# A change to a kernel

A Trainium2 kernel in raw Bass. Each change is traced through the code before it is run; then its result is given, and at the end why.

## The inputs

The reference program's inputs, by name, type and shape:

~~~text
x: float32 [32, 32, 128]
cond_1024: float32 [32, 128]
L0_cond_Wx: float32 [128, 128]
L0_cond_Wh: float32 [128, 128]
L0_cond_b: float32 [128]
L0_ffn_norm_scale: float32 [128]
L0_ffn_wg: float32 [128, 16]
L0_ffn_bg: float32 [16]
L0_ffn_w1: float32 [16, 128, 256]
L0_ffn_b1: float32 [16, 256]
L0_ffn_w2: float32 [16, 128, 128]
L0_ffn_b2: float32 [16, 128]
~~~

## The kernel

This version passes the check below. Parts that the changes do not touch are left out, as marked.

~~~python
import concourse.bass as bass
from concourse import mybir
from contextlib import ExitStack
def adaln_rnn_moe_kernel(nc, x, cond, wx, wh, b, norm_scale, wg, bg, w1, b1, w2, b2, out):
    F32 = mybir.dt.float32
    F32R = mybir.dt.float32r
    U32 = mybir.dt.uint32
    ALU = mybir.AluOpType
    ACT = mybir.ActivationFunctionType
    AX = mybir.AxisListType
    N, T, D = x.shape
    E, H, I2 = w1.shape
    P = 128
    W = 512
    K = 4
    LIMIT, EPS = 7.0, 1e-05
    TL = P // N
    NT = N * T // P
# ... lines 19 to 37 stand in the diff
    STEP_SLOTS = 2
# ... lines 39 to 46 stand in the diff
            return ctx.enter_context(nc.sbuf_tensor(name, shape, dt))
        def pb(name):
            return ctx.enter_context(nc.psum_tensor(name, [P, W], F32))
        def sem(name):
            return ctx.enter_context(nc.semaphore(name))
        rows = sb("rows", [N + 2, D])
        wx_sb = sb("wx_sb", [D, H])
        wh_sb = sb("wh_sb", [H, H])
        x_sb = sb("x_sb", [N, T, D])
# ... lines 56 to 62 stand in the diff
        ident = sb("ident", [P, P])
        zeros = sb("zeros", [P, P])
        ones = sb("ones", [P, 1])
        neg_half = sb("neg_half", [P, 1])
# ... lines 67 to 85 stand in the diff
        xn_lo = sb("xn_lo", [H, NT * P], F32R)
        meansq = sb("meansq", [P, NT])
        rstd = sb("rstd", [P, NT])
        raw = sb("raw", [P, NT, E])
        logits = sb("logits", [P, NT, E])
        top = sb("top", [P, NT, 8])
        top_i = sb("top_i", [P, NT, 8], U32)
        top_f = sb("top_f", [P, NT, K])
        diff = sb("diff", [P, NT, K])
        expo = sb("expo", [P, NT, K])
        den = sb("den", [P, NT])
        inv = sb("inv", [P, NT])
# ... lines 98 to 117 stand in the diff
        b1_loaded = sem("b1_loaded")
        wg_loaded = sem("wg_loaded")
        bg_loaded = sem("bg_loaded")
        b2_loaded = sem("b2_loaded")
        w1_loaded = [sem(f"w1_loaded{g}") for g in range(NG)]
        w2_loaded = [sem(f"w2_loaded{g}") for g in range(NG)]
        warm_ready = sem("warm_ready")
        ident_ready = sem("ident_ready")
        consts_ready = sem("consts_ready")
# ... lines 127 to 134 stand in the diff
        m_mm = sem("m_mm")
        raw_mm = sem("raw_mm")
        raw_read = sem("raw_read")
        m_read = sem("m_read")
# ... lines 139 to 143 left out
        xn_hi_ready = sem("xn_hi_ready")
        xn_ready = sem("xn_ready")
# ... lines 146 to 161 stand in the diff
        stored = sem("stored")
        dve_chain = sem("dve_chain")
        pool_chain = sem("pool_chain")
        block = ctx.enter_context(nc.Block())
        out_v = out.rearrange("n (j s) d -> s n j d", s=TL)
        w1_v = w1.rearrange("e h i -> h e i")
        w2_v = w2.rearrange("e i h -> i e h")
        def cols(c):
            return slice(TILE0[c] * P, TILE0[c + 1] * P)
        def tiles(c):
            return slice(TILE0[c], TILE0[c + 1])
        def group_tiles(g):
            return range(GROUP0[g], GROUP0[g + 1])
        def group_cols(g, at=0):
# ... lines 176 to 178 left out
        def pair_tiles(q):
            return range(2 * q, 2 * q + 2)
        def pair_group(q):
            return GROUP0.index(2 * q + 2) - 1
        def first_pair(c):
            return TILE0[c] // 2
        def unit(u):
            c = max(k for k in range(NC) if UNIT0[k] <= u)
            return c, (u - UNIT0[c]) * EXPERTS[c], EXPERTS[c]
        def part(c, k):
            return slice(k * CHUNKS[c] * P, (k + 1) * CHUNKS[c] * P)
        def width(u):
            c, e0, r = unit(u)
            return r * CHUNKS[c] * P
# ... lines 193 to 200 stand in the diff
        def step_psum(t):
            if t < TL:
                return psY[:, t * N:(t + 1) * N]
            k = t % (TL * XW_TILES)
            return psR[:, k * N:(k + 1) * N]
        def at(table, v):
# ... lines 207 to 246 stand in the diff
            chain = [0]
            def link(ins):
# ... lines 249 to 255 stand in the diff
            nc.gpsimd.memset(ones[:, :], 1.0)
            nc.gpsimd.memset(neg_half[:, :], -0.5)
            nc.gpsimd.memset(euler[:, :, :], 2.718281828459045)
# ... lines 259 to 266 stand in the diff
                pool.wait_ge(m_read, psM_turn(("stats", g)))
                nc.gpsimd.tensor_tensor(rstd[:, ts.start:ts.stop], meansq[:, ts.start:ts.stop],
                                        neg_half[:, :].to_broadcast([P, len(ts)]), ALU.pow).then_inc(rstd_ready, 1)
            def power_expo(q):
                tq = slice(2 * q, 2 * q + 2)
                pool.wait_ge(top_ready, q + 1)
                chain[0] += 1
                nc.gpsimd.tensor_tensor(expo[:, tq, 1:K], euler[:, :, :], diff[:, tq, 1:K],
                                        ALU.pow).then_inc(pool_chain, 1)
# ... lines 276 to 285 stand in the diff
                                        xn_hi[:, group_cols(g)].bitcast(F32), ALU.subtract).then_inc(xn_ready, 1)
            def w1_low(p):
                pool.wait_ge(w1_hi_ready, 2 * p + 2)
                pe_ = slice(2 * p, 2 * p + 2)
                nc.gpsimd.tensor_tensor(w1_lo[:, pe_, 1, :], w1_sb[:, pe_, 1::2], w1_hi[:, pe_, 1, :].bitcast(F32),
                                        ALU.subtract).then_inc(w1_half_ready, 1)
# ... lines 292 to 321 stand in the diff
                acte.wait_ge(step_mm, t + 1)
                nc.scalar.activation(hT[:, (t + 1) * N:(t + 2) * N], step_psum(t), ACT.Tanh,
                                     bias=b_col[:, 0:1]).then_inc(step_done, 1)
            def w1_high(k):
                p, a = k // 2, k % 2
                pe_ = slice(2 * p, 2 * p + 2)
                acte.wait_ge(w1_loaded[2 * p // EG], 16)
                nc.scalar.activation(w1_hi[:, pe_, a, :], w1_sb[:, pe_, a::2], ACT.Copy).then_inc(w1_hi_ready, 1)
            def square(g):
# ... lines 331 to 344 stand in the diff
                if t == TL:
                    square(0)
                elif t == HEAD - 1:
                    square(1)
# ... lines 349 to 355 stand in the diff
                    copy_gates(q)
                for c in at(ROWS_OUT, u - 1):
                    copy_rows(c)
                c, e0, r = unit(u)
# ... lines 360 to 385 stand in the diff
        @block.vector
        def _(dve):
            chain = [0]
            def link(ins):
                chain[0] += 1
                ins.then_inc(dve_chain, 1)
                dve.wait_ge(dve_chain, chain[0])
            def stats(g):
                ts = group_tiles(g)
                n = len(ts)
                dve.wait_ge(m_mm, psM_turn(("stats", g)))
                mean = nc.vector.tensor_scalar(meansq[:, ts.start:ts.stop], psM[:, 0:n], 1.0 / H, EPS, ALU.mult,
                                               ALU.add)
                if g < CHUNKS[0]:
                    mean.then_inc(m_read, 1)
                else:
                    copy_raw(ts, psM).then_inc(m_read, 1)
# ... lines 403 to 405 left out
            def normalise(g):
                m = psM_turn(("rstd", g))
                dve.wait_ge(m_mm, m)
                nc.vector.scalar_tensor_tensor(xn[:, group_cols(g)], hT[:, group_cols(g, N)], b_col[:, 1:2],
                                               psM[:, 0:len(group_tiles(g)) * P], ALU.mult, ALU.mult).then_inc(m_read, 1)
                dve.wait_ge(m_read, m)
                hi = nc.vector.tensor_copy(xn_hi[:, group_cols(g)], xn[:, group_cols(g)])
                if g >= CHUNKS[0]:
                    hi.then_inc(xn_hi_ready, 1)
                    return
                link(hi)
                nc.vector.tensor_tensor(xn_lo[:, group_cols(g)], xn[:, group_cols(g)],
                                        xn_hi[:, group_cols(g)].bitcast(F32), ALU.subtract).then_inc(xn_ready, 1)
            def mark(ins):
                chain[0] += 1
                ins.then_inc(dve_chain, 1)
            def settled():
                dve.wait_ge(dve_chain, chain[0])
# ... lines 424 to 434 left out
            def route_index(q):
                settled()
                ts = slice(2 * q, 2 * q + 2)
                nc.vector.tensor_tensor(diff[:, ts, :], top[:, ts, 0:K], top[:, ts, 0:1].to_broadcast([P, 2, K]),
                                        ALU.subtract).then_inc(top_ready, 1)
                for j in pair_tiles(q):
                    last = nc.vector.max_index(top_i[:, j, :], top[:, j, :], logits[:, j, :])
                mark(last)
            def route_float(q):
                settled()
# ... lines 445 to 455 stand in the diff
                nc.vector.tensor_reduce(gate_sum[:, ts, :], hot[:, ts, :, :], AX.X, ALU.add)
                mark(nc.vector.tensor_reduce(den[:, ts], expo[:, ts, :], AX.X, ALU.add))
            def gates_inverse(q):
                settled()
                mark(nc.vector.reciprocal(inv[:, 2 * q:2 * q + 2], den[:, 2 * q:2 * q + 2]))
# ... lines 461 to 555 stand in the diff
                    for k in range(r):
                        o = part(c, k)
                        last = nc.vector.tensor_scalar(lin[:, v % 2, o], psB[v % 2][:, o],
                                                       one_b1b[:, e0 + k:e0 + k + 1], LIMIT + 1.0, ALU.add, ALU.min)
                    last.then_inc(lin_done, 1)
                for q in at(STATS, v):
                    stats(pair_group(q))
                for q in at(RSTD, v):
                    route_logits(q)
                for q in at(RSTD, v - 1):
# ... lines 566 to 580 stand in the diff
                    route_hot(q)
                for q in at(GATES, v):
                    gates_inverse(q)
# ... lines 584 to 606 stand in the diff
        @block.tensor
        def _(pe):
            def turn(what):
                if psM_turn(what) > 1:
                    pe.wait_ge(m_read, psM_turn(what) - 1)
            def transpose_x(j, bank, k):
                for s in range(TL):
                    o = k * P + s * N
# ... lines 615 to 621 stand in the diff
                                 stop=True, skip_group_check=True)
            def step(t):
                if t:
                    pe.wait_ge(step_done, t)
                if t == XW_TILES * TL:
# ... lines 627 to 640 left out
            def lay_rstd(g):
                pe.wait_ge(rstd_ready, g + 1)
                turn(("rstd", g))
                for k, j in enumerate(group_tiles(g)):
# ... lines 645 to 660 stand in the diff
                    o = bank[:, part(c, k)]
# ... lines 662 to 708 stand in the diff
            x_wx(0, 1)
# ... lines 710 to 744 stand in the diff
                    if c == 0:
                        pe.wait_ge(w1_ready, (e0 + r - 1) // 2 + 1)
# ... lines 747 to 760 stand in the diff
                    if v >= 2:
# ... lines 762 to 772 stand in the diff
                    down(v - LAG)
                for q in at(RSTD, v):
                    lay_rstd(pair_group(q))
                for q in at(GATES_T, v):
# ... lines 777 to 779 left out
            for k in range(2):
                pe.wait_ge(yT_ready, NC + k)
# ... lines 782 to 787 left out
def kernel(**inputs):
# ... lines 789 to 794 left out
    for name in _INS:
        a = _np.ascontiguousarray(inputs[name])
        arrays[f"in_{name}"] = a
        args.append(nc.dram_tensor(f"in_{name}", a.shape, _mybir.dt.from_np(a.dtype), kind="ExternalInput").ap())
# ... lines 799 to 802 left out
~~~

## The check

Each version is built for the chip and then run in the instruction-level simulator with its race detector on. The run must end, and the outputs must be finite and agree with the reference within bounds. A version can fail by a data race, a semaphore race, a deadlock, NaN or inf, wrong values, a read of memory that it has not written, or a refusal by the build. The simulator fills memory that was never written with NaN and refuses most reads of bytes that still belong to an earlier tile.

## Change 1, to the kernel above

~~~diff
--- before.py
+++ after.py
@@ -19,19 +19,18 @@
     NG = 4
     EG = E // NG
     NP = E // 2
-    HI, LO, HI2 = 0, 32, 64
     CHUNKS = [2, 2, 4]
     NC = len(CHUNKS)
     TILE0 = [sum(CHUNKS[:c]) for c in range(NC + 1)]
     EXPERTS = [W // (n * P) for n in CHUNKS]
     UNIT0 = [sum(E // r for r in EXPERTS[:c]) for c in range(NC + 1)]
     NU = UNIT0[NC]
-    WARM, WARM_START = 128, 9
-    LAG = 2
-    SUM_DEPTH = 5
+    WARM, WARM_START, WARM_GAP = 512, 6, 256
+    LAG = 4
+    POOL_LAG = 2
+    ACT_DEPTH, SUM_DEPTH = 6, 5
     GROUP0 = list(range(CHUNKS[0])) + list(range(CHUNKS[0], NT + 1, 2))
-    X_SPLIT = 5
-    W1_SHARED = 2
+    W1_AHEAD, W1_LOW_AHEAD = 5, 3
     XW_TILES = W // P
     NQ = NT // 2
     PW = 2 * P
@@ -39,8 +38,12 @@
     W1_AT = 2
     HEAD = TL * CHUNKS[0]
     STATS = [None] + [(TL * 2 * (q + 1) - 1 - HEAD) // STEP_SLOTS + 1 for q in range(1, NQ)]
-    RSTD, GATES, GATES_T = [[None] + [v + k for v in STATS[1:]] for k in (1, 3, 4)]
-    ROWS_OUT = [UNIT0[c + 1] + LAG + 3 for c in range(NC - 1)] + [None]
+    RSTD = [None] + [v + 1 for v in STATS[1:]]
+    GATES, GATES_T = [[k] + [v + 3 + k for v in STATS[1:]] for k in (0, 1)]
+    ROWS_OUT = [UNIT0[c + 1] + LAG + 2 for c in range(NC - 1)] + [None]
+    GATE_HALF = [2, 0, 1, 2]
+    GATE_GROUPS = 4
+    EQ = E // GATE_GROUPS
     ctx = ExitStack()
     with ctx:
         def sb(name, shape, dt=F32):
@@ -56,7 +59,7 @@
         b1_sb = sb("b1_sb", [E, I2])
         wg_sb = sb("wg_sb", [H, E])
         bg_sb = sb("bg_sb", [P, E])
-        b2_sb = sb("b2_sb", [HI2 + E, H])
+        b2_sb = sb("b2_sb", [E, H])
         w1_sb = sb("w1_sb", [H, E, I2])
         w2_sb = sb("w2_sb", [P, E, H])
         warm = sb("warm", [P, WARM], mybir.dt.bfloat16)
@@ -67,19 +70,14 @@
         euler = sb("euler", [P, 2, K - 1])
         limit_col = sb("limit_col", [P, 1])
         iota_e = sb("iota_e", [P, E])
-        pair_id = sb("pair_id", [P, E])
-        select = sb("select", [P, E, P], F32R)
         wg_scaled = sb("wg_scaled", [H, E])
         b_col = sb("b_col", [P, 2])
         lim_b1a = sb("lim_b1a", [P, E])
         one_b1b = sb("one_b1b", [P, E])
-        b2_hi = sb("b2_hi", [HI2 + E, H], F32R)
-        b2_rows = sb("b2_rows", [P, H], F32R)
         w1_hi = sb("w1_hi", [H, E, 2, P], F32R)
         w1_lo = sb("w1_lo", [H, E, 2, P], F32R)
         xT = sb("xT", [D, NT * P])
         hT = sb("hT", [H, (T + 1) * N])
-        xh = sb("xh", [H, NT * P])
         sq = sb("sq", [H, NT * P])
         xn = sb("xn", [H, NT * P])
         xn_hi = sb("xn_hi", [H, NT * P], F32R)
@@ -98,20 +96,20 @@
         hot = sb("hot", [P, NT, E, K])
         gate_sum = sb("gate_sum", [P, NT, E])
         gates = sb("gates", [P, NT, E])
-        gate_parts = sb("gate_parts", [P, NT, P], F32R)
-        gT = sb("gT", [P, NT * P], F32R)
-        relu_a = sb("relu_a", [P, 2, W])
-        swish = sb("swish", [P, 3, W])
+        gT = sb("gT", [E, NT * P])
+        gate_rows = nc.dram_tensor("gate_rows", [E, NT * P], F32)
+        gate_cols = sb("gate_cols", [P, E, 3 * 2 * P])
         lin = sb("lin", [P, 2, W])
-        act = sb("act", [P, 2, W])
+        act = sb("act", [P, ACT_DEPTH, W])
         actg = sb("actg", [P, SUM_DEPTH, W])
         yT = sb("yT", [P, NT * P])
         y_sb = sb("y_sb", [P, NT, D])
         psA = [pb("psA0"), pb("psA1")]
         psB = [pb("psB0"), pb("psB1")]
-        psG, psY, psR, psM = pb("psG"), pb("psY"), pb("psR"), pb("psM")
+        psX, psY, psR, psM = pb("psX"), pb("psY"), pb("psR"), pb("psM")
         rows_loaded = sem("rows_loaded")
         x0_loaded = sem("x0_loaded")
+        x1_loaded = sem("x1_loaded")
         x_loaded = sem("x_loaded")
         wx_loaded = sem("wx_loaded")
         wh_loaded = sem("wh_loaded")
@@ -127,8 +125,6 @@
         x_t = sem("x_t")
         xT_ready = sem("xT_ready")
         wg_ready = sem("wg_ready")
-        b2_rows_ready = sem("b2_rows_ready")
-        select_ready = sem("select_ready")
         w1_ready = sem("w1_ready")
         w1_half_ready = sem("w1_half_ready")
         w1_hi_ready = sem("w1_hi_ready")
@@ -146,16 +142,20 @@
         top_ready = sem("top_ready")
         index_ready = sem("index_ready")
         hot_ready = sem("hot_ready")
-        parts_ready = sem("parts_ready")
+        scale_done = sem("scale_done")
+        rows_written = sem("rows_written")
+        cols_loaded = [[sem(f"cols_loaded{q}_{k}") for k in range(GATE_GROUPS)] for q in range(NQ)]
+        x_mm = sem("x_mm")
+        x_read = sem("x_read")
         a_mm = sem("a_mm")
         b_mm = sem("b_mm")
-        g_mm = sem("g_mm")
         y_mm = sem("y_mm")
         relu_done = sem("relu_done")
         swish_done = sem("swish_done")
         lin_done = sem("lin_done")
         act_done = sem("act_done")
         actg_done = sem("actg_done")
+        actg_tail = sem("actg_tail")
         yT_ready = sem("yT_ready")
         out_mm = sem("out_mm")
         rows_ready = sem("rows_ready")
@@ -193,8 +193,23 @@
         def pieces(u):
             h = W // 2
             return [slice(0, h), slice(h, W)] if u == NU - 1 else [slice(0, width(u))]
-        def gate_bank(u):
-            return psM if u == NU - 1 else psG
+        def y_bank(c):
+            return psR if c == NC - 1 else psY
+        def gate_slice(q):
+            k = GATE_HALF[q]
+            return slice(k * PW, (k + 1) * PW)
+        def gate_block(u, o):
+            c, e0, r = unit(u)
+            k = GATE_HALF[first_pair(c)] * PW
+            n = CHUNKS[c] * P
+            if r > 1:
+                return gate_cols[:, e0:e0 + r, k:k + n]
+            return gate_cols[:, e0, k + o.start:k + o.stop]
+        def gates_here(eng, u):
+            c, e0, r = unit(u)
+            for q in range(first_pair(c), first_pair(c + 1)):
+                for k in range(e0 // EQ, (e0 + r - 1) // EQ + 1):
+                    eng.wait_ge(cols_loaded[q][k], 16)
         def steps_at(u, slot):
             t = HEAD + STEP_SLOTS * u + slot
             return [t] if slot < STEP_SLOTS and t < T else []
@@ -207,40 +222,60 @@
             return [k for k, w in enumerate(table) if w is not None and w == v]
         def psM_turn(what):
             order = ["rows", "b1"] + [(k, g) for g in range(last_group(0) + 1) for k in ("stats", "rstd")]
-            order.append(("gates", 0))
             later = []
             for q in range(1, NQ):
                 g = pair_group(q)
-                later += [(STATS[q], 1, ("stats", g)), (RSTD[q], 2, ("rstd", g)), (GATES_T[q], 3, ("gates", q))]
-            later += [(ROWS_OUT[c], 4, ("out", c)) for c in range(NC - 1)]
+                later += [(STATS[q], 1, ("stats", g)), (RSTD[q], 2, ("rstd", g))]
             order += [k[2] for k in sorted(later, key=lambda k: k[:2])]
+            return order.index(what) + 1
+        def psX_turn(what):
+            later = [(GATES_T[q], 1, ("gates", q)) for q in range(NQ)]
+            later += [(ROWS_OUT[c], 2, ("out", c)) for c in range(NC - 1)]
+            order = ["x"] + [k[2] for k in sorted(later, key=lambda k: k[:2])]
             return order.index(what) + 1
         @block.sync
         def _(sp):
             sp.dma_start(rows[0:N, :], cond).then_inc(rows_loaded, 16)
             sp.dma_start(x_sb[:, 0:TL, :], x[:, 0:TL, :]).then_inc(x0_loaded, 16)
             sp.dma_start(wx_sb[:, :], wx).then_inc(wx_loaded, 16)
-            sp.dma_start(rows[N:N + 1, :], b.rearrange("(a n) -> a n", a=1)).then_inc(rows_loaded, 16)
-            sp.dma_start(rows[N + 1:N + 2, :], norm_scale.rearrange("(a n) -> a n", a=1)).then_inc(rows_loaded, 16)
-            sp.dma_start(x_sb[:, TL:T, :], x[:, TL:T, :]).then_inc(x_loaded, 16)
+            sp.dma_start(wh_sb[:, :], wh).then_inc(wh_loaded, 16)
+            sp.dma_start(x_sb[:, TL:4 * TL, :], x[:, TL:4 * TL, :]).then_inc(x1_loaded, 16)
             sp.dma_start(wg_sb[:, :], wg).then_inc(wg_loaded, 16)
             for g in range(NG):
                 ge = slice(g * EG, (g + 1) * EG)
                 sp.dma_start(w1_sb[:, ge, :], w1_v[:, ge, :]).then_inc(w1_loaded[g], 16)
                 if g == 0:
                     sp.dma_start(b1_sb[:, :], b1).then_inc(b1_loaded, 16)
+                    sp.dma_start(x_sb[:, 4 * TL:T, :], x[:, 4 * TL:T, :]).then_inc(x_loaded, 16)
                 if g == 1:
                     sp.dma_start(bg_sb[:, :], bg.partition_broadcast(P)).then_inc(bg_loaded, 16)
+            for g in range(NG):
+                ge = slice(g * EG, (g + 1) * EG)
                 sp.dma_start(w2_sb[:, ge, :], w2_v[:, ge, :]).then_inc(w2_loaded[g], 16)
-            for r in (HI, LO, HI2):
-                sp.dma_start(b2_sb[r:r + E, :], b2).then_inc(b2_loaded, 16)
-            for c in range(NC):
-                if c < NC - 1:
-                    sp.wait_ge(m_read, psM_turn(("out", c)))
-                else:
-                    sp.wait_ge(rows_ready, 2)
+            sp.dma_start(b2_sb[:, :], b2).then_inc(b2_loaded, 16)
+            def spread_gates(q):
+                qc = slice(q * PW, (q + 1) * PW)
+                sp.wait_ge(x_read, psX_turn(("gates", q)))
+                sp.dma_start(gate_rows[:, qc], gT[:, qc]).then_inc(rows_written, 16)
+                sp.wait_ge(rows_written, 16 * (q + 1))
+                if GATE_HALF[q] in GATE_HALF[:q]:
+                    sp.wait_ge(actg_done, UNIT0[1])
+                for k in range(GATE_GROUPS):
+                    es = slice(k * EQ, (k + 1) * EQ)
+                    sp.dma_start(gate_cols[:, es, gate_slice(q)],
+                                 gate_rows[es, qc].partition_broadcast(P)).then_inc(cols_loaded[q][k], 16)
+            def store_rows(c):
                 for s in range(TL):
                     sp.dma_start(out_v[s][:, tiles(c), :], y_sb[s * N:(s + 1) * N, tiles(c), :]).then_inc(stored, 16)
+            for q in range(3):
+                spread_gates(q)
+            sp.wait_ge(x_read, psX_turn(("out", 0)))
+            store_rows(0)
+            spread_gates(3)
+            sp.wait_ge(x_read, psX_turn(("out", 1)))
+            store_rows(1)
+            sp.wait_ge(rows_ready, 2)
+            store_rows(2)
             sp.wait_ge(stored, 16 * TL * NC)
         @block.gpsimd
         def _(pool):
@@ -249,7 +284,6 @@
                 chain[0] += 1
                 ins.then_inc(pool_chain, 1)
                 pool.wait_ge(pool_chain, chain[0])
-            pool.dma_start(wh_sb[:, :], wh).then_inc(wh_loaded, 16)
             link(nc.gpsimd.memset(zeros[:, :], 0.0))
             nc.gpsimd.affine_select(out=ident[:, :], in_=zeros[:, :], compare_op=ALU.not_equal, fill=1.0, base=0,
                                     pattern=[[-1, P]], channel_multiplier=1).then_inc(ident_ready, 1)
@@ -259,8 +293,7 @@
             nc.gpsimd.memset(limit_col[:, :], LIMIT)
             nc.gpsimd.memset(expo[:, :, 0:1], 1.0)
             nc.gpsimd.iota(iota_e[:, :], pattern=[[1, E]], base=0, channel_multiplier=0,
-                           allow_small_or_imprecise_dtypes=True)
-            nc.gpsimd.memset(gate_parts[:, :, :].bitcast(F32), 0.0).then_inc(consts_ready, 1)
+                           allow_small_or_imprecise_dtypes=True).then_inc(consts_ready, 1)
             pool.wait_ge(consts_ready, 1)
             def power_rstd(g):
                 ts = group_tiles(g)
@@ -276,10 +309,10 @@
             def place_expo(q):
                 pool.wait_ge(pool_chain, chain[0])
                 pool.wait_ge(index_ready, q + 1)
-                for j in pair_tiles(q):
-                    last = nc.gpsimd.tensor_tensor(hot[:, j, :, :], hot[:, j, :, :],
-                                                   expo[:, j:j + 1, :].to_broadcast([P, E, K]), ALU.mult)
-                last.then_inc(hot_ready, 1)
+                tq = slice(2 * q, 2 * q + 2)
+                nc.gpsimd.tensor_tensor(hot[:, tq, :, :], hot[:, tq, :, :],
+                                        expo[:, tq, :].rearrange("p j (o k) -> p j o k", o=1)
+                                        .to_broadcast([P, 2, E, K]), ALU.mult).then_inc(hot_ready, 1)
             def xn_low(g):
                 pool.wait_ge(xn_hi_ready, g - CHUNKS[0] + 1)
                 nc.gpsimd.tensor_tensor(xn_lo[:, group_cols(g)], xn[:, group_cols(g)],
@@ -292,30 +325,45 @@
             def add_residuals(q):
                 qc = slice(q * PW, (q + 1) * PW)
                 pool.wait_ge(step_done, 2 * TL * (q + 1))
-                pool.wait_ge(xT_ready, 3)
-                nc.gpsimd.tensor_tensor(xh[:, qc], xT[:, qc], hT[:, N + q * PW:N + (q + 1) * PW],
+                pool.wait_ge(x_read, psX_turn("x"))
+                nc.gpsimd.tensor_tensor(xT[:, qc], xT[:, qc], hT[:, N + q * PW:N + (q + 1) * PW],
                                         ALU.add).then_inc(xh_ready, 1)
+            def gate_product(u):
+                pool.wait_ge(act_done, u + 1)
+                gates_here(pool, u)
+                if u >= SUM_DEPTH:
+                    pool.wait_ge(y_mm, u - SUM_DEPTH + 1)
+                w = slice(0, width(u))
+                r = unit(u)[2]
+                nc.gpsimd.tensor_tensor(actg[:, u % SUM_DEPTH, w].rearrange("p (r n) -> p r n", r=r),
+                                        act[:, u % ACT_DEPTH, w].rearrange("p (r n) -> p r n", r=r),
+                                        gate_block(u, w).rearrange("p (r n) -> p r n", r=r) if r == 1
+                                        else gate_block(u, w), ALU.mult).then_inc(actg_done, 1)
+            w1_low(0)
             power_rstd(0)
+            w1_low(1)
             power_rstd(1)
+            w1_low(2)
             power_expo(0)
             place_expo(0)
-            w1_low(2)
-            for v in range(NU + 1):
+            for v in range(NU - 1 + POOL_LAG):
                 for q in at(RSTD, v - 1):
                     xn_low(pair_group(q))
                     place_expo(q)
                 for q in at(STATS, v):
                     power_rstd(pair_group(q))
-                if W1_SHARED <= v + 3 < NP:
-                    w1_low(v + 3)
+                if v + W1_LOW_AHEAD < NP:
+                    w1_low(v + W1_LOW_AHEAD)
                 for q in at(RSTD, v):
                     power_expo(q)
-                for q in at(GATES, v):
-                    if q == 1:
-                        add_residuals(0)
+                if v >= POOL_LAG:
+                    gate_product(v - POOL_LAG)
+                for q in at(GATES, v - 1):
                     add_residuals(q)
         @block.scalar
         def _(acte):
+            acte.dma_start(rows[N:N + 1, :], b.rearrange("(a n) -> a n", a=1)).then_inc(rows_loaded, 16)
+            acte.dma_start(rows[N + 1:N + 2, :], norm_scale.rearrange("(a n) -> a n", a=1)).then_inc(rows_loaded, 16)
             acte.wait_ge(ident_ready, 1)
             nc.scalar.activation(act[:, 0, 0:1], zeros[:, 0:1], ACT.Gelu_apprx_sigmoid)
             def tanh(t):
@@ -331,14 +379,14 @@
                 acte.wait_ge(step_done, TL * GROUP0[g + 1])
                 nc.scalar.activation(sq[:, group_cols(g)], hT[:, group_cols(g, N)], ACT.Square).then_inc(sq_ready, 1)
             def copy_gates(q):
-                m = psM_turn(("gates", q))
-                acte.wait_ge(m_mm, m)
-                nc.scalar.activation(gT[:, q * PW:(q + 1) * PW], psM[:, 0:PW], ACT.Copy).then_inc(m_read, 1)
+                m = psX_turn(("gates", q))
+                acte.wait_ge(x_mm, m)
+                nc.scalar.activation(gT[:, q * PW:(q + 1) * PW], psX[0:E, 0:PW], ACT.Copy).then_inc(x_read, 1)
             def copy_rows(c):
-                m = psM_turn(("out", c))
-                acte.wait_ge(m_mm, m)
-                nc.scalar.activation(y_sb[:, tiles(c), :].rearrange("p j d -> p (j d)"), psM[:, 0:CHUNKS[c] * P],
-                                     ACT.Copy).then_inc(m_read, 1)
+                m = psX_turn(("out", c))
+                acte.wait_ge(x_mm, m)
+                nc.scalar.activation(y_sb[:, tiles(c), :].rearrange("p j d -> p (j d)"), psX[:, 0:CHUNKS[c] * P],
+                                     ACT.Copy).then_inc(x_read, 1)
             acte.wait_ge(m_read, psM_turn("rows"))
             for t in range(HEAD):
                 tanh(t)
@@ -349,7 +397,7 @@
                 elif W1_AT <= t:
                     w1_high(t - W1_AT - (t > TL))
             acte.wait_ge(consts_ready, 1)
-            for k in range(HEAD - W1_AT - 2, 2 * NP):
+            for k in range(HEAD - W1_AT - 2, 2 * W1_AHEAD):
                 w1_high(k)
             for u in range(NU):
                 for q in at(GATES_T, u - 1):
@@ -360,26 +408,25 @@
                 if u == 0:
                     acte.wait_ge(m_read, psM_turn("b1"))
                 acte.wait_ge(a_mm, u + 1)
-                if u >= 2:
-                    acte.wait_ge(swish_done, u - 1)
                 for k in range(r):
                     if k == 1:
                         for t in steps_at(u, 0):
                             tanh(t)
                     o = part(c, k)
-                    last = nc.scalar.activation(relu_a[:, u % 2, o], psA[u % 2][:, o], ACT.Relu, scale=-1.0,
+                    last = nc.scalar.activation(psA[u % 2][:, o], psA[u % 2][:, o], ACT.Relu, scale=-1.0,
                                                 bias=lim_b1a[:, e0 + k:e0 + k + 1])
                 last.then_inc(relu_done, 1)
                 acte.wait_ge(relu_done, u + 1)
-                if u >= 3:
-                    acte.wait_ge(act_done, u - 2)
                 w = width(u)
-                nc.scalar.activation(swish[:, u % 3, 0:w], relu_a[:, u % 2, 0:w], ACT.Gelu_apprx_sigmoid, scale=-1.0,
+                nc.scalar.activation(psA[u % 2][:, 0:w], psA[u % 2][:, 0:w], ACT.Gelu_apprx_sigmoid, scale=-1.0,
                                      bias=limit_col[:, :]).then_inc(swish_done, 1)
                 for t in steps_at(u, 1):
                     tanh(t)
                 for q in at(STATS, u + 1):
                     square(pair_group(q))
+                if u + W1_AHEAD < NP:
+                    w1_high(2 * (u + W1_AHEAD))
+                    w1_high(2 * (u + W1_AHEAD) + 1)
             acte.wait_ge(out_mm, 1)
             nc.scalar.activation(y_sb[:, NT - 4:NT - 2, :].rearrange("p j d -> p (j d)"), psA[0][:, 0:PW],
                                  ACT.Copy).then_inc(rows_ready, 1)
@@ -445,11 +492,12 @@
                 mark(nc.vector.tensor_copy(top_f[:, 2 * q:2 * q + 2, :], top_i[:, 2 * q:2 * q + 2, 0:K]))
             def route_hot(q):
                 settled()
-                for j in pair_tiles(q):
-                    last = nc.vector.tensor_tensor(
-                        hot[:, j, :, :], iota_e[:, :].rearrange("p (e o) -> p e o", o=1).to_broadcast([P, E, K]),
-                        top_f[:, j:j + 1, :].to_broadcast([P, E, K]), ALU.is_equal)
-                last.then_inc(index_ready, 1)
+                ts = slice(2 * q, 2 * q + 2)
+                nc.vector.tensor_tensor(
+                    hot[:, ts, :, :],
+                    iota_e[:, :].rearrange("p (a e o) -> p a e o", a=1, o=1).to_broadcast([P, 2, E, K]),
+                    top_f[:, ts, :].rearrange("p j (o k) -> p j o k", o=1).to_broadcast([P, 2, E, K]),
+                    ALU.is_equal).then_inc(index_ready, 1)
             def gates_sum(q):
                 dve.wait_ge(hot_ready, q + 1)
                 ts = slice(2 * q, 2 * q + 2)
@@ -461,95 +509,57 @@
             def gates_scale(q):
                 settled()
                 ts = slice(2 * q, 2 * q + 2)
-                mark(nc.vector.tensor_tensor(
+                nc.vector.tensor_tensor(
                     gates[:, ts, :], gate_sum[:, ts, :],
-                    inv[:, ts].rearrange("p (j o) -> p j o", o=1).to_broadcast([P, 2, E]), ALU.mult))
-            def gates_high(q):
-                settled()
-                ts = slice(2 * q, 2 * q + 2)
-                mark(nc.vector.tensor_copy(
-                    gate_parts[:, ts, :].rearrange("p j (a e) -> p j a e", a=P // HI2)[:, :, :, 0:E],
-                    gates[:, ts, :].rearrange("p j (o e) -> p j o e", o=1).to_broadcast([P, 2, P // HI2, E])))
-            def gates_low(q):
-                settled()
-                ts = slice(2 * q, 2 * q + 2)
-                nc.vector.tensor_tensor(gate_parts[:, ts, LO:LO + E], gates[:, ts, :],
-                                        gate_parts[:, ts, HI:HI + E].bitcast(F32),
-                                        ALU.subtract).then_inc(parts_ready, 1)
-            def copy_gates(q):
-                m = psM_turn(("gates", q))
-                dve.wait_ge(m_mm, m)
-                nc.vector.tensor_copy(gT[:, q * PW:(q + 1) * PW], psM[:, 0:PW]).then_inc(m_read, 1)
+                    inv[:, ts].rearrange("p (j o) -> p j o", o=1).to_broadcast([P, 2, E]),
+                    ALU.mult).then_inc(scale_done, 1)
             def w1_low(p):
                 pe_ = slice(2 * p, 2 * p + 2)
-                for a in range(2 if p < W1_SHARED else 1):
-                    dve.wait_ge(w1_hi_ready, 2 * p + a + 1)
-                    last = nc.vector.tensor_tensor(w1_lo[:, pe_, a, :], w1_sb[:, pe_, a::2],
-                                                   w1_hi[:, pe_, a, :].bitcast(F32), ALU.subtract)
-                last.then_inc(w1_ready, 1)
-            def round_b2():
-                dve.wait_ge(b2_loaded, 48)
-                link(nc.vector.tensor_copy(b2_hi[HI2:HI2 + E, :], b2_sb[HI2:HI2 + E, :]))
-                nc.vector.tensor_copy(b2_rows[HI:HI + E, :], b2_sb[HI:HI + E, :])
-                nc.vector.tensor_copy(b2_rows[LO:LO + E, :], b2_sb[LO:LO + E, :])
-                nc.vector.tensor_tensor(b2_rows[HI2:HI2 + E, :], b2_sb[HI2:HI2 + E, :],
-                                        b2_hi[HI2:HI2 + E, :].bitcast(F32), ALU.subtract).then_inc(b2_rows_ready, 1)
+                dve.wait_ge(w1_hi_ready, 2 * p + 1)
+                nc.vector.tensor_tensor(w1_lo[:, pe_, 0, :], w1_sb[:, pe_, 0::2], w1_hi[:, pe_, 0, :].bitcast(F32),
+                                        ALU.subtract).then_inc(w1_ready, 1)
             def add_h(c):
                 dve.wait_ge(y_mm, UNIT0[c + 1])
                 dve.wait_ge(xh_ready, first_pair(c + 1))
-                nc.vector.tensor_tensor(yT[:, cols(c)], xh[:, cols(c)], psY[:, 0:CHUNKS[c] * P],
+                nc.vector.tensor_tensor(yT[:, cols(c)], xT[:, cols(c)], y_bank(c)[:, 0:CHUNKS[c] * P],
                                         ALU.add).then_inc(yT_ready, 1)
             nc.vector.memset(warm[:, :], 0.0).then_inc(warm_ready, 1)
-            nc.vector.memset(b2_rows[:, :].bitcast(F32), 0.0)
             dve.wait_ge(m_mm, psM_turn("rows"))
             nc.vector.tensor_copy(hT[:, 0:N], psM[:, 0:N])
             nc.vector.tensor_copy(b_col[:, :], psM[:, N:N + 2]).then_inc(m_read, 1)
             dve.wait_ge(x_t, 1)
             nc.vector.tensor_copy(xT[:, 0:P], psB[0][:, 0:P]).then_inc(xT_ready, 1)
+            dve.wait_ge(x_t, 2)
+            nc.vector.tensor_copy(xT[:, P:2 * P], psB[0][:, P:2 * P]).then_inc(xT_ready, 1)
             dve.wait_ge(m_read, psM_turn("rows"))
             dve.wait_ge(wg_loaded, 16)
             nc.vector.tensor_scalar(wg_scaled[:, :], wg_sb[:, :], b_col[:, 1:2], None, ALU.mult).then_inc(wg_ready, 1)
-            dve.wait_ge(x_t, 2)
-            nc.vector.tensor_copy(xT[:, P:4 * P], psB[1][:, 0:3 * P]).then_inc(xT_ready, 1)
-            dve.wait_ge(ident_ready, 1)
-            link(nc.vector.tensor_tensor(pair_id[:, :], ident[:, HI:HI + E], ident[:, LO:LO + E], ALU.add))
-            nc.vector.tensor_copy(select[:, :, :], pair_id[:, :].rearrange("p (e o) -> p e o", o=1)
-                                  .to_broadcast([P, E, P])).then_inc(select_ready, 1)
             dve.wait_ge(m_mm, psM_turn("b1"))
             nc.vector.tensor_scalar(lim_b1a[:, :], psM[:, 0:E], -1.0, LIMIT, ALU.mult, ALU.add)
             nc.vector.tensor_scalar(one_b1b[:, :], psM[:, E:2 * E], 1.0, None, ALU.add).then_inc(m_read, 1)
+            stats(0)
+            dve.wait_ge(x_t, 3)
+            nc.vector.tensor_copy(xT[:, 2 * P:4 * P], psB[1][:, 0:2 * P]).then_inc(xT_ready, 1)
             w1_low(0)
-            stats(0)
-            w1_low(1)
             normalise(0)
             stats(1)
             dve.wait_ge(raw_mm, 1)
             copy_raw(pair_tiles(0), psB[0]).then_inc(raw_read, 1)
-            round_b2()
+            normalise(1)
             dve.wait_ge(consts_ready, 1)
             dve.wait_ge(bg_loaded, 16)
-            normalise(1)
             route_logits(0)
             route_top(0)
             route_index(0)
             route_float(0)
             route_hot(0)
-            w1_low(2)
-            dve.wait_ge(x_t, 3)
-            nc.vector.tensor_copy(xT[:, 4 * P:NT * P], psG[:, 0:(NT - 4) * P]).then_inc(xT_ready, 1)
-            gates_sum(0)
-            gates_inverse(0)
-            gates_scale(0)
-            gates_high(0)
-            gates_low(0)
-            for v in range(NU + 1):
+            w1_low(1)
+            for v in range(NU):
                 for c in range(NC - 1):
                     if v == UNIT0[c + 1] + LAG:
                         add_h(c)
                 for q in at(RSTD, v - 1):
                     normalise(pair_group(q))
-                for q in at(GATES_T, v):
-                    gates_low(q)
                 if v < NU:
                     c, e0, r = unit(v)
                     dve.wait_ge(b_mm, v + 1)
@@ -566,15 +576,6 @@
                     route_float(q)
                 for q in at(GATES, v):
                     gates_sum(q)
-                if 1 <= v <= NU:
-                    u = v - 1
-                    dve.wait_ge(g_mm, u + 1)
-                    dve.wait_ge(act_done, u + 1)
-                    if u >= SUM_DEPTH:
-                        dve.wait_ge(y_mm, u - SUM_DEPTH + 1)
-                    for o in pieces(u):
-                        nc.vector.tensor_tensor(actg[:, u % SUM_DEPTH, o], act[:, u % 2, o], gate_bank(u)[:, o],
-                                                ALU.mult).then_inc(actg_done, 1)
                 for q in at(RSTD, v):
                     route_top(q)
                 for q in at(RSTD, v - 1):
@@ -584,23 +585,33 @@
                 if v < NU:
                     dve.wait_ge(lin_done, v + 1)
                     dve.wait_ge(swish_done, v + 1)
+                    if v >= ACT_DEPTH:
+                        dve.wait_ge(actg_done, v - ACT_DEPTH + 1)
                     w = width(v)
-                    nc.vector.scalar_tensor_tensor(act[:, v % 2, 0:w], lin[:, v % 2, 0:w], 1.0 - LIMIT,
-                                                   swish[:, v % 3, 0:w], ALU.max, ALU.mult).then_inc(act_done, 1)
-                if v + 3 < NP:
-                    w1_low(v + 3)
+                    nc.vector.scalar_tensor_tensor(act[:, v % ACT_DEPTH, 0:w], lin[:, v % 2, 0:w], 1.0 - LIMIT,
+                                                   psA[v % 2][:, 0:w], ALU.max, ALU.mult).then_inc(act_done, 1)
                 if v == 0:
-                    copy_gates(0)
+                    dve.wait_ge(x_mm, psX_turn("x"))
+                    nc.vector.tensor_copy(xT[:, 4 * P:NT * P], psX[:, 0:(NT - 4) * P]).then_inc(x_read, 1)
+                    w1_low(2)
+                if v + W1_LOW_AHEAD < NP:
+                    w1_low(v + W1_LOW_AHEAD)
                 for q in at(RSTD, v):
                     route_index(q)
                 for q in at(GATES, v):
                     gates_scale(q)
-                    gates_high(q)
+            u = NU - 1
+            dve.wait_ge(act_done, NU)
+            gates_here(dve, u)
+            dve.wait_ge(y_mm, u - SUM_DEPTH + 1)
+            for o in pieces(u):
+                nc.vector.tensor_tensor(actg[:, u % SUM_DEPTH, o], act[:, u % ACT_DEPTH, o], gate_block(u, o),
+                                        ALU.mult).then_inc(actg_tail, 1)
             dve.wait_ge(y_mm, NU)
             dve.wait_ge(xh_ready, NQ)
             for k in range(2):
                 o = slice((NT - 4 + 2 * k) * P, (NT - 2 + 2 * k) * P)
-                nc.vector.tensor_tensor(yT[:, o], xh[:, o], psY[:, k * PW:(k + 1) * PW], ALU.add).then_inc(yT_ready, 1)
+                nc.vector.tensor_tensor(yT[:, o], xT[:, o], y_bank(NC - 1)[:, k * PW:(k + 1) * PW], ALU.add).then_inc(yT_ready, 1)
             dve.wait_ge(out_mm, 2)
             nc.vector.tensor_copy(y_sb[:, NT - 2:NT, :], psA[1][:, 0:PW].rearrange("p (j d) -> p j d", d=D)
                                   ).then_inc(rows_ready, 1)
@@ -615,7 +626,10 @@
                     last = nc.tensor.transpose(bank[:, o:o + N], x_sb[:, j * TL + s, :], ident[0:N, 0:N])
                 return last
             def x_wx(j, n):
-                pe.wait_ge(xT_ready, 1 if j == 0 else 2 if j < XW_TILES else 3)
+                if j < XW_TILES:
+                    pe.wait_ge(xT_ready, 1 if j == 0 else 2 if j == 1 else 3)
+                else:
+                    pe.wait_ge(x_read, psX_turn("x"))
                 k = j % XW_TILES
                 bank = psY if j == 0 else psR
                 nc.tensor.matmul(bank[:, k * P:(k + n) * P], wx_sb[:, :], xT[:, j * P:(j + n) * P], start=True,
@@ -645,16 +659,18 @@
                     last = nc.tensor.transpose(psM[:, k * P:(k + 1) * P], rstd[:, j:j + 1].to_broadcast([P, P]),
                                                ident[:, :])
                 last.then_inc(m_mm, 1)
-            def keep_warm(n):
+            def keep_warm(n, w=WARM_GAP):
                 for _ in range(n):
-                    nc.tensor.matmul(psA[1][:, 0:WARM], warm[:, 0:P], warm[:, 0:WARM], start=True, stop=True)
+                    nc.tensor.matmul(psA[1][:, 0:w], warm[:, 0:P], warm[:, 0:w], start=True, stop=True)
+            def turn_x(what):
+                if psX_turn(what) > 1:
+                    pe.wait_ge(x_read, psX_turn(what) - 1)
             def transpose_gates(q):
-                pe.wait_ge(parts_ready, q + 1)
-                turn(("gates", q))
+                pe.wait_ge(scale_done, q + 1)
+                turn_x(("gates", q))
                 for k, j in enumerate(pair_tiles(q)):
-                    last = nc.tensor.transpose(psM[:, k * P:(k + 1) * P], gate_parts[:, j, :].bitcast(F32),
-                                               ident[:, :])
-                last.then_inc(m_mm, 1)
+                    last = nc.tensor.transpose(psX[0:E, k * P:(k + 1) * P], gates[:, j, :], ident[:, :])
+                last.then_inc(x_mm, 1)
             def up(u, a, bank, done):
                 c, e0, r = unit(u)
                 for k in range(r):
@@ -662,47 +678,42 @@
                     for m, (w, x_part) in enumerate(((w1_hi, xn_hi), (w1_lo, xn_hi), (w1_hi, xn_lo))):
                         last = nc.tensor.matmul(o, w[:, e0 + k, a, :], x_part[:, cols(c)], start=(m == 0), stop=(m == 2))
                 last.then_inc(done, 1)
-            def lay_gates(u):
-                c, e0, r = unit(u)
-                n = CHUNKS[c] * P
-                if u == UNIT0[c]:
-                    pe.wait_ge(m_read, psM_turn(("gates", first_pair(c + 1) - 1)))
-                if u == NU - 1:
-                    pe.wait_ge(m_read, psM_turn(("out", NC - 2)))
-                elif u >= 1:
-                    pe.wait_ge(actg_done, u)
-                for k in range(r):
-                    last = nc.tensor.matmul(gate_bank(u)[:, k * n:(k + 1) * n], select[:, e0 + k, :], gT[:, cols(c)],
-                                            start=True, stop=True)
-                last.then_inc(g_mm, 1)
             def down(u):
                 c, e0, r = unit(u)
                 n = CHUNKS[c] * P
+                bank = y_bank(c)
                 if u == UNIT0[c]:
-                    if c:
+                    if c == 0:
+                        pe.wait_ge(b2_loaded, 16)
+                    elif c < NC - 1:
                         pe.wait_ge(yT_ready, c)
-                    nc.tensor.matmul(psY[:, 0:n], b2_rows[:, :], gT[:, cols(c)], start=True, stop=False)
-                pe.wait_ge(actg_done, u + len(pieces(u)))
+                    pe.wait_ge(x_read, psX_turn(("gates", first_pair(c + 1) - 1)))
+                    nc.tensor.matmul(bank[:, 0:n], b2_sb[:, :], gT[:, cols(c)], start=True, stop=False)
+                if u < NU - 1:
+                    pe.wait_ge(actg_done, u + 1)
+                else:
+                    pe.wait_ge(actg_tail, len(pieces(u)))
                 if c == 0:
                     pe.wait_ge(w2_loaded[(e0 + r - 1) // EG], 16)
                 for k in range(r):
-                    last = nc.tensor.matmul(psY[:, 0:n], w2_sb[:, e0 + k, :], actg[:, u % SUM_DEPTH, part(c, k)],
+                    last = nc.tensor.matmul(bank[:, 0:n], w2_sb[:, e0 + k, :], actg[:, u % SUM_DEPTH, part(c, k)],
                                             start=False, stop=(e0 + k == E - 1))
                 last.then_inc(y_mm, 1)
             def transpose_out(c):
                 pe.wait_ge(yT_ready, c + 1)
-                turn(("out", c))
+                turn_x(("out", c))
                 for k in range(CHUNKS[c]):
                     j = TILE0[c] + k
-                    last = nc.tensor.transpose(psM[:, k * P:(k + 1) * P], yT[:, j * P:(j + 1) * P], ident[:, :])
-                last.then_inc(m_mm, 1)
+                    last = nc.tensor.transpose(psX[:, k * P:(k + 1) * P], yT[:, j * P:(j + 1) * P], ident[:, :])
+                last.then_inc(x_mm, 1)
             pe.wait_ge(warm_ready, 1)
-            keep_warm(WARM_START)
+            keep_warm(WARM_START, WARM)
             pe.wait_ge(ident_ready, 1)
             pe.wait_ge(rows_loaded, 48)
             nc.tensor.transpose(psM[:, 0:N + 2], rows[:, :], ident[0:N + 2, 0:N + 2]).then_inc(m_mm, 1)
             pe.wait_ge(x0_loaded, 16)
             transpose_x(0, psB[0], 0).then_inc(x_t, 1)
+            keep_warm(1)
             pe.wait_ge(wx_loaded, 16)
             pe.wait_ge(wh_loaded, 16)
             pe.wait_ge(m_read, psM_turn("rows"))
@@ -710,35 +721,41 @@
             for t in range(HEAD):
                 step(t)
                 if t == 0:
-                    pe.wait_ge(x_loaded, 16)
-                if t < 3:
-                    last = transpose_x(t + 1, psB[1], t)
-                if t == 2:
-                    last.then_inc(x_t, 1)
-                if t == 3:
+                    keep_warm(3)
+                elif t == 1:
+                    pe.wait_ge(x1_loaded, 16)
+                    transpose_x(1, psB[0], 1).then_inc(x_t, 1)
+                elif t == 2:
+                    transpose_x(2, psB[1], 0)
+                    keep_warm(1)
+                elif t == 3:
                     x_wx(1, 1)
-                if t == 4:
+                    keep_warm(1)
+                elif t == TL:
                     pe.wait_ge(b1_loaded, 16)
                     turn("b1")
                     for a in range(2):
                         last = nc.tensor.transpose(psM[:, a * E:(a + 1) * E], b1_sb[:, a::2], ident[0:E, 0:E])
                     last.then_inc(m_mm, 1)
-                if t == TL + 1:
+                    keep_warm(2)
+                elif t == TL + 1:
                     pe.wait_ge(consts_ready, 1)
                     sums(0).then_inc(m_mm, 1)
-                if 3 <= t < HEAD - 1:
+                    keep_warm(2)
+                elif t == TL + 2:
+                    transpose_x(3, psB[1], 1).then_inc(x_t, 1)
                     keep_warm(1)
-                if t == HEAD - 1:
+                else:
                     lay_rstd(0)
+                    keep_warm(2)
             sums(1).then_inc(m_mm, 1)
             pe.wait_ge(wg_ready, 1)
             raw_logits(pair_tiles(0), psB[0]).then_inc(raw_mm, 1)
-            for j in range(4, NT):
-                if j == X_SPLIT:
-                    lay_rstd(1)
-                last = transpose_x(j, psG, j - 4)
-            last.then_inc(x_t, 1)
+            pe.wait_ge(x_loaded, 16)
+            transpose_x(4, psX, 0)
+            lay_rstd(1)
             x_wx(2, XW_TILES - 2)
+            transpose_x(5, psX, 1)
             for v in range(NU + LAG):
                 if v < NU:
                     c, e0, r = unit(v)
@@ -747,14 +764,13 @@
                     if v == UNIT0[c]:
                         pe.wait_ge(xn_ready, last_group(c) + 1)
                     if v >= 2:
-                        pe.wait_ge(relu_done, v - 1)
+                        pe.wait_ge(act_done, v - 1)
                     up(v, 0, psA[v % 2], a_mm)
                     for t in steps_at(v, 0):
                         step(t)
-                    if v == 1:
-                        transpose_gates(0)
-                        pe.wait_ge(b2_rows_ready, 1)
-                        pe.wait_ge(select_ready, 1)
+                    if v == 0:
+                        transpose_x(6, psX, 2)
+                        transpose_x(7, psX, 3).then_inc(x_mm, 1)
                     for q in at(STATS, v):
                         sums(pair_group(q))
                         raw_logits(pair_tiles(q), psM).then_inc(m_mm, 1)
@@ -762,11 +778,9 @@
                         pe.wait_ge(lin_done, v - 1)
                     if v == 0:
                         pe.wait_ge(raw_read, 1)
-                    if c == 0 and (e0 + r - 1) // 2 >= W1_SHARED:
-                        pe.wait_ge(w1_half_ready, (e0 + r - 1) // 2 - W1_SHARED + 1)
+                    if c == 0:
+                        pe.wait_ge(w1_half_ready, (e0 + r - 1) // 2 + 1)
                     up(v, 1, psB[v % 2], b_mm)
-                if 1 <= v <= NU:
-                    lay_gates(v - 1)
                 for t in steps_at(v, 1):
                     step(t)
                 if v >= LAG:
~~~

### Trace

1. The hunks in order.
- Constants: `LAG = 4`, `POOL_LAG = 2`, `ACT_DEPTH, SUM_DEPTH = 6, 5`, new `GATES`, `GATE_HALF`, `EQ`.
- Buffers: `select`, `gate_parts`, `xh`, `relu_a`, `swish`, `b2_hi`, `b2_rows` go. `gate_cols`, DRAM `gate_rows`, a deeper `act` and a smaller `gT` come. Bank `psG` becomes `psX`.
- Semaphores: `x1_loaded`, `scale_done`, `rows_written`, `cols_loaded`, `x_mm`, `x_read`, `actg_tail`.
- Helpers: `y_bank`, `gate_block`, `gates_here`, `psX_turn`.
- Sync: load order, `spread_gates`, stores.
- Pool: whole-pair `hot`, in-place residual in `xT`, `gate_product`, `w1_low` from pair 0.
- Scalar: two row loads, in-place relu and gelu in `psA`, `copy_gates`, later `w1_high`.
- Vector: 4-D `route_hot`, direct `gates_scale`, `psA` as operand, the tail product.
- Tensor: transposes of x, gates and output into `psX`, `down` with `b2_sb`.

2. Sizes. The HEAD branches fit TL = 4, so N = 32, T = 32, HEAD = 8 and NT = 8. STATS = [None,4,8,12]. The expert ordering fits E = 16: EXPERTS = [2,2,1], UNIT0 = [0,8,16,32], NU = 32, NP = 8. Then RSTD = [None,5,9,13], GATES = [0,7,11,15], GATES_T = [1,8,12,16], ROWS_OUT = [14,22,None].

3. Space. `gate_cols` takes 16*768*4 = 49152 bytes. Weights and x (`w1_sb`, `w1_hi`, `w1_lo`, `w2_sb`, `x_sb`) are 73728. `act`, `actg`, `lin` are 26624. `xT`, `hT`, `sq`, `xn`, `xn_hi`, `xn_lo`, `gT`, `yT`, `y_sb` are 36992. The rest is about 10.7 KB. The total is near 197200 bytes. The Trainium skill's SBUF page gives about 208 KiB usable (212992), so it fits. PSUM is `psA` 2, `psB` 2, `psX`, `psY`, `psR`, `psM`: eight banks.

4. Early x. `transpose_x(1, psB[0], 1)` follows `step(0)`, hence `xT_ready` 1, so DVE has finished its first read of `psB[0]`. `x_t` is 1, 2 (t=1), 3 (t=6), and DVE copies tiles 0, 1, then 2 and 3. `x_wx(1,1)` at t=3 waits for 2, `x_wx(2,2)` for 3. `x1_loaded` covers tiles 1 to 3, and `x_loaded` is awaited before tile 4. Does `x_wx(2,2)` with `start=True` spoil `psR` sums? Steps 4 to 7 in that bank are issued, and `sums(1)` stands behind the square that waits for their tanh. Closed. `rows_loaded` is fed by two queues, but its only wait is for the full 48.

5. psX turns: x 1, gates0 2, gates1 3, gates2 4, out0 5, gates3 6, out1 7. Tiles 4 to 7 fill columns 0 to 511, with `x_mm` 1 on tile 7. DVE copies at v=0 and raises `x_read`. `transpose_gates(0)` waits `turn_x` for 1, and each later use for the previous turn. No second engine touches the bank meanwhile. The two `x_read` producers, DVE for turn 1 and ACT for turns 2 to 7, are ordered through `x_mm`, so no wait has an ambiguous increment. The call lines 777-779 are left out; `at(GATES_T, v)` just before them and ACT's `u - 1` places give the same order.

6. Operands. `gates[:, j, :]` is [128,16] into `psX[0:E, ...]`, 16 by 128. `b2_sb` and `gT` both have 16 partitions from 0. `gate_product` runs on GpSimd: `actg`, `act`, `gate_cols` are all SBUF. For r=2 the shapes are [128,2,256], for r=1 [128,1,512]. DVE's `scalar_tensor_tensor` has one PSUM input, `psA`. ACT writes fp32 to PSUM, a 4-byte dtype. `route_hot` has three free dims per operand; the DVE scalar-operand page describes three 3-D patterns, and partitions are carried separately. Closed.

7. Spreading gates. ACT writes `gT`; sync waits for `x_read` 2, writes `gate_rows`, waits for `rows_written` 16, then broadcasts. That is the completion wait the DMA page requires for a read of another DMA's bytes. q=1,2,3 wait for 32, 48, 64. Each `cols_loaded[q][k]` has one DMA. Halves are q0: 512, q1: 0, q2: 256, q3: 512. Does q3 overwrite chunk 0's gates? `sp.wait_ge(actg_done, UNIT0[1])` waits for 8, when products 0 to 7 are done. Chunk 2 reads 256 to 767, and `gates_here` waits for both pairs.

8. Rings. `act` slot v%6: DVE at v=6 waits for `actg_done` 1, at v=31 for 26. `actg` slot u%5: Pool at u=5 waits for `y_mm` 1. Pool's v runs 0 to 32, so u runs 0 to 30. Unit 31 belongs to DVE, slot 1, after `y_mm` 27, which retires unit 26. PE's `down(31)` waits for `actg_tail` 2, both pieces.

9. psA in place. ACT relu, `relu_done`, gelu, `swish_done`; DVE reads, `act_done`. PE's `up(v, 0, ...)` waits for `act_done` v-1, so unit v-2 has been read. The removed wait `swish_done, u - 1` guarded `relu_a`, which is gone. `keep_warm` writes `psA[1]` only before the unit loop, on the same engine. Closed.

10. Residual in place. Does Pool overwrite `xT` while PE still reads it? q=0 waits for `step_done` 8, after `x_wx(0,1)` and `x_wx(1,1)`. q=1 waits for 16, after `x_wx(2,2)`. q=2 waits for 24; the `x_wx` of tiles 4 to 7 is at t=16, though its body is left out. The wait `x_read` 1 also places all DVE writes of `xT` earlier. Closed on the ordering shown.

11. Y banks. Chunks 0 and 1 use `psY`; `down(8)` waits for `yT_ready` 1. Chunk 2 uses `psR` from v=20 with no `yT_ready` wait. Could tanh(31) still read `psR`? `sums` for group 4 at v=12 depends on the square awaiting `step_done` 32. The last step is in unit 11. Closed. Each chunk's b2 matmul has `start=True` and the expert matmuls accumulate behind it in its own columns.

12. Low weights. ACT makes k=0 to 3 in HEAD, 4 to 9 before the units, 10 to 15 at u=0 to 2. Pool does pairs 0,1,2, then v+3 up to 7. DVE does 0 and 1 early, 2 at v=0, then v+3. PE v=2 needs `w1_ready` 3, produced in DVE v=0, and that waits only for `x_mm` 1, posted before `up(0,1)`. No cycle.

13. Deadlock round the gates. DVE v=0 scales pair 0, PE transposes at v=1, ACT copies at u=2, sync spreads, Pool product 0 is at v=2, PE `down(0)` at v=4, and DVE first needs `actg_done` at v=6. For pair 3: DVE v=15, PE v=16 (needs copy_rows(0), ACT u=15), ACT u=17, Pool product 16 at v=18, DVE needs it at v=22. Sync handles out0 (turn 5) before gates3 (turn 6). `add_h(0)` at DVE v=12 needs PE v=11, hence Pool product 7 at v=9, whose `power_expo(2)` needs DVE v=9 only. No cycle. The startup order Pool `w1_low(0)`, `power_rstd(0)`, PE `lay_rstd(0)` at t=7 also runs forward.

14. Pool constants: `consts_ready` now sits on the iota. Each Pool core works in order and completion needs all cores, so the earlier memsets have finished. `gates_scale` reads `gate_sum` after the `den` and `inv` marks. Closed.

15. Values: gates are now carried in fp32 without splitting, b2 and gates multiply in fp32, and every unit's gate column matches its expert index.

16. No fault was found. The riskiest access is pair 3's broadcast into half 2 of `gate_cols`, closed by `sp.wait_ge(actg_done, UNIT0[1])`; next is the in-place `psA`, closed by `pe.wait_ge(act_done, v - 1)`. The forecast is that the version passes.

Verdict before the run: it passes the check (chance of passing: 85 in 100).

### Result

The version passed the check. It also gave the right result on a Trainium2 chip.

## Why change 1 passed

A near version failed with a data race:

~~~text
PsumBankConflict: PSUM bank conflict (core 0): DVE READ(psB1) and the earlier PE WRITE(psB1) both use PSUM bank 3, partitions 0-31, and nothing orders them: the earlier instruction is PE instruction #27 and engine DVE is only synchronized with PE instructions through #22.
Prior Instruction I-1020 :  PE Matmult out=[dt.float32@psB1_set+224:[[512, 128], [1, 32]]] in=[dt.float32@ident_set:[[128, 32], [1, 32]], dt.float32@x_sb_set+1408:[[4096, 32], [1, 128]]] start_tensor_calc=True stop_tensor_calc=True is_transpose=True tile_size=(32, 128) tile_position=(0, 0) 
[cut]
~~~

From that version to this one:

~~~diff
--- before.py
+++ after.py
@@ -531,5 +531,5 @@
             nc.vector.tensor_copy(xT[:, 0:P], psB[0][:, 0:P]).then_inc(xT_ready, 1)
             dve.wait_ge(x_t, 2)
-            nc.vector.tensor_copy(xT[:, P:2 * P], psB[1][:, 0:P]).then_inc(xT_ready, 1)
+            nc.vector.tensor_copy(xT[:, P:2 * P], psB[0][:, P:2 * P]).then_inc(xT_ready, 1)
             dve.wait_ge(m_read, psM_turn("rows"))
             dve.wait_ge(wg_loaded, 16)
@@ -540,5 +540,5 @@
             stats(0)
             dve.wait_ge(x_t, 3)
-            nc.vector.tensor_copy(xT[:, 2 * P:4 * P], psB[1][:, P:3 * P]).then_inc(xT_ready, 1)
+            nc.vector.tensor_copy(xT[:, 2 * P:4 * P], psB[1][:, 0:2 * P]).then_inc(xT_ready, 1)
             w1_low(0)
             normalise(0)
@@ -725,7 +725,7 @@
                 elif t == 1:
                     pe.wait_ge(x1_loaded, 16)
-                    transpose_x(1, psB[1], 0).then_inc(x_t, 1)
+                    transpose_x(1, psB[0], 1).then_inc(x_t, 1)
                 elif t == 2:
-                    transpose_x(2, psB[1], 1)
+                    transpose_x(2, psB[1], 0)
                     keep_warm(1)
                 elif t == 3:
@@ -744,5 +744,5 @@
                     keep_warm(2)
                 elif t == TL + 2:
-                    transpose_x(3, psB[1], 2).then_inc(x_t, 1)
+                    transpose_x(3, psB[1], 1).then_inc(x_t, 1)
                     keep_warm(1)
                 else:
~~~

The version holds because no PE write to a bank falls beside a DVE read of it. Tile 1 goes to the bank of tile 0: `transpose_x(1, psB[0], 1)`. It stands behind `x_wx(0, 1)`, which waits for `xT_ready` 1, so DVE has finished reading tile 0. DVE reads tile 1 after `x_t` 2. The next writer of `psB[0]`, `raw_logits(pair_tiles(0), psB[0])`, stands behind `x_wx(1, 1)`, which waits for `xT_ready` 2. Tiles 2 and 3 fill `psB[1]`; `dve.wait_ge(x_t, 3)` holds the read until both are written, and `x_wx(2, XW_TILES - 2)` waits for `xT_ready` 3 before `up(1, 1, ...)` writes the bank.

The near version put tiles 1, 2 and 3 in `psB[1]`. The message's output offset 224 is 128 + 96, and the source offset 1408 is (2*4 + 3)*128: the last transpose of tile 2. The DVE read is the tile 1 copy, released by `x_t` 2: every later DVE read of `psB[1]` waits for `x_t` 3 or for `b_mm`, which PE raises only after tile 2 is written. PE writes tile 2 at t = 2, and waits for `xT_ready` 2 only at t = 3. Disjoint columns do not help: the PSUM skill page and the message both count by bank and 32-partition quadrant.

The trace in hindsight. The forecast was right. Step 4 decided it: it names the wait before the second write of `psB[0]` and the `x_t` counts. It did not ask what writes either bank after the copies; `xT_ready` 2 and 3 close that. Step 12 is false where it says `w1_ready` 3 "waits only for `x_mm` 1": `w1_low(2)` also waits for `w1_hi_ready` 5, and DVE reaches it after `b_mm` 1, `lin_done` 1 and `swish_done` 1. All come from unit 0 or earlier, so no cycle follows. Step 5 rests partly on the left-out gate calls and step 10 on the body at t = 16; the pass settles both orders for the simulator.

To carry over. When a change repacks transposed tiles into PSUM banks and splits their copies, check for each copy that the next PE write anywhere in that bank and quadrant waits for the copy, even when the columns differ.
